# A change to a kernel

A Trainium2 kernel in raw Bass. Each change is traced through the code before it is run; then its result is given, and at the end why.

## The inputs

From the reference program:

~~~python
kernel_name = 'mk_sandwich_d1_jaxref_r4_a9de32'
_drawn_inputs = setup_inputs
def setup_inputs(seed: int=0):
    np.random.seed(seed)
    _w = jnp.asarray
    def _L0_attn_setup():
        import jax, jax.numpy as jnp
        import numpy as np
        B, S, D, H = (2, 512, 512, 16)
        HD = D // H
        SCALE = 1.0 / np.sqrt(D).astype(np.float32)
        key = jax.random.key(seed)
        k1, k2, k3 = jax.random.split(key, 3)
        x = jax.random.normal(k1, (B, S, D), dtype=jnp.float32)
        W_qkv = jax.random.normal(k2, (3 * D, D), dtype=jnp.float32) * (1.0 / np.sqrt(D))
        W_proj = jax.random.normal(k3, (D, D), dtype=jnp.float32) * (1.0 / np.sqrt(D))
        return {'x': x, 'W_qkv': W_qkv, 'W_proj': W_proj}
    _L0_attn_in = _L0_attn_setup()
    def _L0_ffn_setup():
        import jax, jax.numpy as jnp
        import numpy as np
        B, S, D = (2, 512, 512)
        MOE_D = 352
        E = 16
        K = 6
        ALPHA = 0.001
        def _moe_forward(x, gate_w, w_gate, w_up, w_down):
            b, s, d = x.shape
            T = b * s
            h = x.reshape(T, d)
            logits = h @ gate_w.T
            scores = jax.nn.softmax(logits.astype(jnp.float32), axis=-1)
            topk_w, topk_idx = jax.lax.top_k(scores, K)
            cw = jnp.zeros((T, E), jnp.float32)
            cw = cw.at[jnp.arange(T)[:, None], topk_idx].add(topk_w)
            y = jnp.zeros((T, d), x.dtype)
            for e in range(E):
                g = h @ w_gate[e].T
                u = h @ w_up[e].T
                out = jax.nn.silu(g) * u @ w_down[e].T
                y = y + cw[:, e:e + 1].astype(x.dtype) * out
            counts = jnp.sum(jax.nn.one_hot(topk_idx.reshape(b, s * K), E, dtype=jnp.float32), axis=1)
            ce = counts * (E / (s * K))
            scores_bse = scores.reshape(b, s, E)
            aux = jnp.mean(jnp.sum(ce * scores_bse.mean(axis=1), axis=1)) * ALPHA
            return (y.reshape(b, s, d), aux)
        key = jax.random.key(seed)
        ks = jax.random.split(key, 5)
        sd = 1.0 / np.sqrt(D)
        sm = 1.0 / np.sqrt(MOE_D)
        return {'x': jax.random.normal(ks[0], (B, S, D), jnp.float32), 'gate_w': jax.random.normal(ks[1], (E, D), jnp.float32) * sd, 'w_gate': jax.random.normal(ks[2], (E, MOE_D, D), jnp.float32) * sd, 'w_up': jax.random.normal(ks[3], (E, MOE_D, D), jnp.float32) * sd, 'w_down': jax.random.normal(ks[4], (E, D, MOE_D), jnp.float32) * sm}
    _L0_ffn_in = _L0_ffn_setup()
    _d = {'L0_attn_x': _L0_attn_in['x'], 'L0_attn_W_qkv': _L0_attn_in['W_qkv'], 'L0_attn_W_proj': _L0_attn_in['W_proj'], 'L0_ffn_gate_w': _L0_ffn_in['gate_w'], 'L0_ffn_w_gate': _L0_ffn_in['w_gate'], 'L0_ffn_w_up': _L0_ffn_in['w_up'], 'L0_ffn_w_down': _L0_ffn_in['w_down']}
    _x0 = _d['L0_attn_x']
    _d['L0_attn_x'] = jax.random.normal(jax.random.fold_in(jax.random.key(seed), 1), (1, 2048, 512), dtype=_x0.dtype)
    del _x0
    return _d
def setup_inputs(seed=0):
    import zlib
    import numpy as np
    out = dict(_drawn_inputs(seed))
    spreads = {}
    factors = {}
    for name, (base, spread) in spreads.items():
        noise = np.random.default_rng([zlib.crc32(name.encode()), seed]).standard_normal(out[name].shape)
        drawn = base * np.exp(spread * noise) if base else spread * noise
        out[name] = jnp.asarray(drawn.astype(out[name].dtype))
    for name, factor in factors.items():
        out[name] = (out[name] * factor).astype(out[name].dtype)
    return out
~~~

## The kernel

This version passes the check below. Parts that the changes do not touch are left out, as marked.

~~~python
from contextlib import ExitStack
import numpy as np
import concourse.bass as bass
from concourse import mybir
F32 = mybir.dt.float32
F32R = mybir.dt.float32r
ALU = mybir.AluOpType
ACT = mybir.ActivationFunctionType
AX_X = mybir.AxisListType.X
P = 128
T, D, H = 2048, 512, 16
HD = D // H
E, F, TOPK = 16, 352, 6
KC = D // P
NT = T // P
NB = 512
NTB = T // NB
EPS = 1e-5
SCALE = float(1.0 / np.sqrt(D))
# ... lines 20 to 95 left out
def embed_qkv(nc, ctx, space, x_dram, wqkv_dram, rows, v_all, ident, ln_consts, qk_dram, multi, stack1, early_landed,
              head0_max_landed, parked, masks):
    sb = lambda n, s, d: space.enter_context(nc.sbuf_tensor(n, s, d))
    pb = lambda n, s: space.enter_context(nc.psum_tensor(n, s, F32))
# ... lines 100 to 439 left out
def attention(nc, ctx, rows, v_all, ident, qk_dram, multi, stack1, early_landed, head0_max_landed, parked, masks, flat, wproj_dram,
              wgate_dram, wproj_landed, units, spent):
    sb = lambda n, s, d: ctx.enter_context(nc.sbuf_tensor(n, s, d))
    pb = lambda n, s: ctx.enter_context(nc.psum_tensor(n, s, F32))
# ... lines 444 to 509 left out
        assert [s.num for s in spent] == list(range(spent[0].num, spent[0].num + len(spent)))
# ... lines 511 to 565 left out
    def act_part(act):
# ... lines 567 to 577 left out
        def head(h, p, visit, first, last):
            for t, (j, kp, c0) in enumerate(S_TILES):
# ... lines 580 to 587 left out
                nc.scalar.activation(prob[:, t % RING, :, c0:NB], sp_[:, t % 2, :, c0:NB], ACT.Exp,
                                     scale=SCALE).then_inc(prob_ready, 1)
# ... lines 590 to 662 left out
    def pe_part(pe):
# ... lines 664 to 710 left out
        def scores(h, p, t):
# ... lines 712 to 714 left out
            for b in range(2):
# ... lines 716 to 721 left out
                if diagonal:
                    mask = mask_k[:, :] if b and not skipped else mask_k[:, P:2 * P]
# ... lines 724 to 800 left out
F16 = mybir.dt.float16
SLOTS = T // P
FORCED = 3
STAGED = 2
TILES = (T * TOPK + E * (P - 1)) // P
QUADS = -(-(T * TOPK // P - FORCED - 3 * E) // 4)
DOUBLES = (TILES - 4 * QUADS - E - FORCED) // 2
SINGLES = TILES - 4 * QUADS - 2 * DOUBLES - FORCED
assert SINGLES >= E
KINDS = ((4, 0, QUADS), (2, QUADS, QUADS + DOUBLES), (1, QUADS + DOUBLES, QUADS + DOUBLES + SINGLES))
# ... lines 811 to 828 left out
STRIDE = SLOTS + 1
NO_SLOT = E * STRIDE
WINDOW = (E - TOPK + 1) * STRIDE
HCH = ((0, 128), (128, 128), (256, 96))
W_PARTS = tuple((c * 2 * F, (c + 1) * 2 * F) for c in range(KC)) + tuple((GU + c * D, GU + (c + 1) * D) for c in range(3))
GU_PARTS = KC
NP = len(W_PARTS)
CODE_BIT = 65536
KIND_AT = 32
# ... lines 838 to 841 left out
HOT_RING = 4
EDGES_POOL = (10, 13)
EDGE_ITEMS = [(s, k) for s in range(NT) if s not in EDGES_POOL for k in range(TOPK)]
# ... lines 845 to 858 left out
def split_plan():
    front, back = [{t: [] for t in range(TILES)} for _ in range(2)]
    for b in range(STAGED, BLOCKS):
        f, n, after_one = FIRST[b - 1], SIZE[b - 1], SIZE[b - 2] == 1
        for i in range(NP):
# ... lines 864 to 867 left out
            elif n == 1:
                (front[f] if 2 <= i < GU_PARTS else back[f + (1 if i >= GU_PARTS else -1)]).append((b, i))
            elif i < GU_PARTS:
# ... lines 871 to 875 left out
assert ([q for t in range(TILES) for q in FRONT_SPLITS[t] + BACK_SPLITS[t]] ==
        [(b, i) for b in range(STAGED, BLOCKS) for i in range(NP)])
def shared_space(ctx, nc, big, parts):
    with ExitStack() as inner:
        small = [inner.enter_context(nc.sbuf_tensor(*part)) for part in parts]
    return small, [ctx.enter_context(nc.sbuf_tensor(*one)) for one in big]
def layer_stage(nc, embed, attend, attended, x_dram, wproj_landed, w_dram, h_dram, acc_dram, list_dram, chosen_dram, out_dram, rows, flat, ident, ln_consts):
    with ExitStack() as ctx:
        sb = lambda n, s, d: ctx.enter_context(nc.sbuf_tensor(n, s, d))
        pb = lambda n, s: ctx.enter_context(nc.psum_tensor(n, s, F32))
        sem = lambda n: ctx.enter_context(nc.semaphore(n))
# ... lines 887 to 889 left out
        ((x_in, branch, cw, spare_id, token_iota,
          scratch, ones16, before16, lane_iota, edge_iota, zero16), (w_raw[1],)) = shared_space(ctx, nc, (("m_w_raw1", [P, WCOLS], F32),), (
              ("p_x_in", [P, 4, D], F32), ("p_branch", [P, 2, D], F32), ("r_cw", [P, NT, E], F32),
              ("c_spare_id", [P, 1], F32), ("c_token", [P, NT], F32),
              ("c_scratch", [P, P], F32), ("c_ones16", [P, P], F16), ("c_before16", [P, P], F16),
              ("c_lane", [P, P], F16), ("c_edge", [P, NO_SLOT], F16),
              ("c_zero16", [P, P], F16)))
        (p_at_hi, p_at_lo, zeros, turned_in, half, empty), (w_hi[1],) = shared_space(ctx, nc, (("m_w_hi1", [P, WCOLS], F32R),), (
            ("p_at_hi", [P, 2, KC, P], F32R), ("p_at_lo", [P, 2, KC, P], F32R), ("p_zeros", [P, HROW], F32),
            ("r_turned_in", [E, 4 * P], F32), ("r_half", [P, NO_SLOT], F32), ("r_empty", [P, NO_SLOT], F32)))
        (p_w_hi, p_w_lo), (w_lo[1],) = shared_space(ctx, nc, (("m_w_lo1", [P, WCOLS], F32R),), (
            ("p_w_hi", [P, KC, D], F32R), ("p_w_lo", [P, KC, D], F32R)))
        w_raw[0], w_hi[0], w_lo[0] = sb("m_w_raw0", [P, WCOLS], F32), sb("m_w_hi0", [P, WCOLS], F32R), sb("m_w_lo0", [P, WCOLS], F32R)
        ((codes, code_int, lane_int, lane_f, mask, earlier, top, total, in_batch, found, unused, rows_of, rows_int, whole_rows, free_rows,
          taken, ends, col_part, col_sum, past_sum, lead, ones_row, block_rows, skip, not_past, first_row),
         (gathered,)) = shared_space(ctx, nc, (("gathered", [P, 4, HROW], F32),), (
             ("r_codes", [P, NT, 8], F32), ("r_code_int", [P, NT, 8], I32), ("r_lane_int", [P, NT, 8], I32),
             ("r_lane_f", [P, NT, 8], F32), ("r_mask", [P, NT, E], F16), ("r_earlier", [P, len(BATCHES) + 1, E], F16),
             ("r_top", [P, NT, 1], F32), ("r_total", [P, NT, 1], F32), ("r_in_batch", [P, E], F32), ("t_found", [P, NO_SLOT - 1], F32), ("r_unused", [P, 592], F32),
             ("t_rows_of", [P, E], F32), ("t_rows_int", [P, E], I32), ("t_whole_rows", [P, E], I32), ("t_free_rows", [P, E], I32),
             ("t_taken", [P, E], F32), ("t_ends", [P, 3, E + 1], F32),
             ("t_col_part", [P, E], F32), ("t_col_sum", [P, 1], F32), ("t_past_sum", [P, 1], F32), ("c_lead", [P, E], F32),
             ("c_ones_row", [P, E], F32), ("c_block_rows", [P, 1], F32), ("c_skip", [P, 3, E], F32),
             ("t_not_past", [P, E + 1], F32), ("t_first_row", [P, E], F32)))
        (hn,), (y_out,) = shared_space(ctx, nc, (("m_y_out", [P, 4, D], F32),), (("p_hn", [P, 4, D], F32),))
        (edge_hot, best, logits), (late,) = shared_space(ctx, nc, (("m_late", [P, 7, D], F32),), (
            ("r_edge_hot", [P, HOT_RING, TOPK, WINDOW], F16), ("r_best", [P, NT, 8], F32), ("r_logits", [P, NT, E], F32)))
        (lane_hot, scores, rest, code), (gate, act_f, at_hi, at_lo) = shared_space(ctx, nc, (
            ("m_gate", [P, 2, F], F32), ("m_act", [P, 2, F], F32), ("m_at_hi", [P, 2, 3, P], F32R), ("m_at_lo", [P, 2, 3, P], F32R)), (
            ("r_lane_hot", [P, HOT_RING, TOPK, P], F16), ("r_scores", [P, NT, E + 2], F32), ("r_rest", [P, NT, E + 2], F32),
            ("r_code", [P, NT, E], F32)))
        ids = sb("list_ids", [P, NO_SLOT + 4], I32)
        expert_of, column_of = sb("expert_of", [P, 1], I32), sb("column_of", [P, 1], I32)
        chosen_of = sb("chosen_of", [P, E], F32)
# ... lines 924 to 927 left out
        (ht,), (ht_hi, ht_lo) = shared_space(ctx, nc, (("m_ht_hi", [P, 2, KC, P], F32R), ("m_ht_lo", [P, 2, KC, P], F32R)), (
# ... lines 929 to 938 left out
        list_ps = pb("p_list_ps", [P, NB])
# ... lines 940 to 953 left out
        cw_ready, mask_ready, rank_ready, earlier_ready = sem("p_cw_ready"), sem("p_mask_ready"), sem("p_rank_ready"), sem("p_earlier_ready")
        code_ready, coded, listed = sem("p_code_ready"), sem("p_coded"), sem("p_listed")
        lane_done, edge_act, edge_dve, edge_pool = (sem(f"p_{n}") for n in ("lane_done", "edge_act", "edge_dve", "edge_pool"))
        halved, chosen_stored, chosen_landed = sem("p_halved"), sem("p_chosen_stored"), sem("p_chosen_landed")
# ... lines 958 to 964 stand in the diff
        ht_ready, ht_hi_done, ht_lo_done = sem("m_ht_ready"), sem("m_ht_hi_done"), sem("m_ht_lo_done")
        picked_done, share_done = sem("m_picked_done"), sem("m_share_done")
        g_ready, u_ready, gate_done, act_done = sem("m_g_ready"), sem("m_u_ready"), sem("m_gate_done"), sem("m_act_done")
        at_ready, at_hi_done, at_lo_done = sem("m_at_ready"), sem("m_at_hi_done"), sem("m_at_lo_done")
# ... lines 969 to 975 left out
        block = ctx.enter_context(nc.Block())
# ... lines 977 to 980 left out
        def splits_before(b):
            return (b - STAGED) * NP
        def first_in_block(t):
            return t == FIRST[BLOCK_OF[t]]
        def table_entry(table, b):
            at = next(KIND_AT * k + ENTRY[b] - lo for k, (n, lo, hi) in enumerate(KINDS) if lo <= ENTRY[b] < hi)
            return table[at:at + 1, 0:1]
        def window(k):
            return slice((TOPK - 1 - k) * STRIDE, (TOPK - 1 - k) * STRIDE + WINDOW)
        def row_id(t):
            b = BLOCK_OF[t]
            if b < FORCED:
                return ids[:, b * STRIDE:b * STRIDE + 1]
# ... lines 994 to 1009 left out
        def wait_summed(eng, t):
            if t in POOL_SUMS:
                eng.wait_ge(pool_summed, POOL_SUMS.index(t) + 1)
            else:
                eng.wait_ge(pe_summed, PE_SUMS.index(t) + 1)
# ... lines 1015 to 1017 left out
        def _(sp):
# ... lines 1019 to 1025 left out
            for t in range(LOGITS_IN[-1] + 3):
# ... lines 1027 to 1033 left out
                if t in ZERO_AT:
                    h = ZERO_AT.index(t)
# ... lines 1036 to 1038 left out
                    if h == 0:
                        sp.dma_start(h_dram[T:T + P, :], zeros[:]).then_inc(cleared, 16)
                        sp.wait_ge(wexp_lo_done, NP)
                        sp.dma_start(w_raw[0][:], w_dram[1]).then_inc(wexp_landed, 16)
                for b, (lo, hi) in enumerate(BATCHES):
# ... lines 1044 to 1047 left out
            def load_gate_up(b):
                e = sp.value_load(table_entry(expert_of, b), min_val=0, max_val=E - 1)
                sp.dma_start(raw_of(b)[:, 0:GU], w_dram[bass.ds(e, 1), :, 0:GU].rearrange("a p n -> (a p) n")
                             ).then_inc(gu_landed[b % 2], 16)
                return e
            def load_down(b, e):
                sp.dma_start(raw_of(b)[:, GU:WCOLS], w_dram[bass.ds(e, 1), :, GU:WCOLS].rearrange("a p n -> (a p) n")
                             ).then_inc(down_landed[b % 2], 16)
# ... lines 1056 to 1062 stand in the diff
            sp.wait_ge(h_landed[1], 16)
            for a, z, landed in ((0, GU, gu_landed), (GU, WCOLS, down_landed)):
                sp.dma_start(w_raw[1][:, a:z], w_dram[STAGED, :, a:z]).then_inc(landed[STAGED % 2], 16)
            sp.wait_ge(tables, TABLES)
            sp.wait_ge(ids_stored, 16)
            fetch_ids(FORCED)
            for kind, (size, lo, hi) in enumerate(KINDS):
                sp.dma_start(chosen_dram[lo:hi, :], chosen_of[KIND_AT * kind:KIND_AT * kind + hi - lo, :]).then_inc(chosen_stored, 16)
            for b in range(FORCED + 1, FORCED + AHEAD):
                fetch_ids(b)
            sp.wait_ge(chosen_stored, 16 * len(KINDS))
            sp.dma_start(chosen[:, 0:LISTED, :], chosen_dram.unsqueeze(0).to_broadcast([P, LISTED, E])).then_inc(chosen_landed, 16)
            sp.wait_ge(wexp_lo_done, 2 * NP)
            load_down(3, load_gate_up(3))
            for b in range(STAGED, BLOCKS):
                if b >= FORCED and b + AHEAD < BLOCKS:
                    done = b + AHEAD - ID_RING
                    if done >= FORCED:
# ... lines 1081 to 1083 left out
                if b + 2 < BLOCKS:
                    sp.wait_ge(w_lo_done, splits_before(b) + GU_PARTS)
                    e = load_gate_up(b + 2)
                    sp.wait_ge(w_lo_done, splits_before(b) + NP)
# ... lines 1088 to 1090 left out
            sp.dma_start(late[:], sum_rows(1, 8, NT - 1)).then_inc(folded[1], 16)
# ... lines 1092 to 1104 left out
        def _(pool):
# ... lines 1106 to 1112 left out
            def constants():
# ... lines 1114 to 1123 left out
                for kind, (size, lo, hi) in enumerate(KINDS):
                    pool.wait_ge(made, 10 + kind)
# ... lines 1126 to 1130 left out
                nc.gpsimd.memset(not_past[:], 0.0).then_inc(made, 1)
                nc.gpsimd.memset(first_row[:], 0.0).then_inc(made, 1)
                nc.gpsimd.memset(ends[:, :, 0:1], 0.0).then_inc(made, 1)
                nc.gpsimd.memset(chosen[:, LISTED:BLOCKS, :], 0.0).then_inc(made, 1)
                constant(earlier[:, 0, :], pattern=[[STRIDE, E]], base=1 - CODE_BIT // P)
                nc.gpsimd.iota(ids[:, NO_SLOT - 1:NO_SLOT + 4], pattern=[[0, 5]], base=T, channel_multiplier=1).then_inc(made, 1)
                pool.wait_ge(made, CONSTANTS - 2 - FORCED)
# ... lines 1138 to 1143 left out
            def inverse_deviation(t, which):
# ... lines 1145 to 1148 left out
                nc.gpsimd.tensor_tensor(p_veps[:, which], p_mv[:, which, j, 1:2], ln_consts[:, 0:1], ALU.add).then_inc(p_norm[which], 1)
                nc.gpsimd.tensor_scalar(p_minus[:, which], p_mv[:, which, j, 0:1], -1.0, None, ALU.mult).then_inc(p_norm[which], 1)
# ... lines 1151 to 1157 left out
            for t in range(NT + 1):
# ... lines 1159 to 1162 left out
                if t < NT:
                    pool.wait_ge(branch_ready, t + 1)
                    pool.wait_ge(x_landed[t % 4], 16 * (t // 4 + 1))
                    nc.gpsimd.tensor_tensor(rows[:, t, :], branch[:, t % 2, :], x_in[:, t % 4, :], ALU.add).then_inc(x1_ready, 1)
            for s in EDGES_POOL:
                pool.wait_ge(coded, BATCH_OF[s] + 1)
                pool.wait_ge(listed, s - HOT_RING + 1)
                for k in range(TOPK):
                    nc.gpsimd.tensor_scalar(edge_hot[:, s % HOT_RING, k, :], edge_iota[:, window(k)], codes[:, s, k:k + 1], 2.0,
                                            ALU.is_le, ALU.mult).then_inc(edge_pool, 1)
            def gather(t):
                b = BLOCK_OF[t]
                if b >= FORCED and first_in_block(t):
                    pool.wait_ge(ids_landed[b % ID_RING], 16 * ((b - FORCED) // ID_RING + 1))
# ... lines 1177 to 1203 left out
            def add_loaded(t):
                pool.wait_ge(acc_summed[LAST_LOAD_OF[t]], 16)
                nc.gpsimd.tensor_tensor(final_tile(t), final_tile(t), last_tiles(t, t + 1)[:, 0, :], ALU.add).then_inc(pool_summed, 1)
# ... lines 1207 to 1220 left out
        def _(act):
            def attention_high(t):
# ... lines 1223 to 1225 left out
                nc.scalar.activation(p_at_hi[:, t % 2].rearrange("p c q -> p (c q)"), at_ps2[:, t % 2, :],
                                     ACT.Copy).then_inc(p_at_hi_done, 1)
# ... lines 1228 to 1230 left out
            nc.scalar.activation(p_w_hi[:, 0], w_proj[:, 0, :], ACT.Copy).then_inc(p_w_hi_done, 1)
            attention_high(0)
            for c in range(1, KC):
                nc.scalar.activation(p_w_hi[:, c], w_proj[:, c, :], ACT.Copy).then_inc(p_w_hi_done, 1)
            last_output()
            def static_split(b, i):
                a, z = W_PARTS[i]
                act.wait_ge(wexp_landed, 16 * (b + 1))
                nc.scalar.activation(w_hi[b][:, a:z], w_raw[0][:, a:z], ACT.Copy).then_inc(wexp_hi_done, 1)
            edged = [0]
            def edges(count):
                for s, k in EDGE_ITEMS[edged[0]:edged[0] + count]:
                    if k == 0:
                        act.wait_ge(coded, BATCH_OF[s] + 1)
                        if s >= HOT_RING:
                            act.wait_ge(listed, s - HOT_RING + 1)
                    nc.scalar.activation(edge_hot[:, s % HOT_RING, k, :], edge_iota[:, window(k)], ACT.Sign,
                                         bias=codes[:, s, k:k + 1], scale=JUST_UNDER).then_inc(edge_act, 1)
                edged[0] += count
            def scaled_branch(s):
# ... lines 1251 to 1253 left out
                nc.scalar.activation(branch[:, s % 2, :], prj[:, s % 2, :], ACT.Identity, bias=p_shift[:, 0, s % 2],
                                     scale=p_rstd[:, 0, s % 2]).then_inc(branch_ready, 1)
            def scaled_rows(s):
# ... lines 1257 to 1260 left out
                nc.scalar.activation(hn[:, s % 4, :], rows[:, s, :], ACT.Identity, bias=p_shift[:, 1, s % 2],
                                     scale=p_rstd[:, 1, s % 2]).then_inc(hn_ready, 1)
            def copy_normal(s):
# ... lines 1264 to 1266 left out
                nc.scalar.activation(ht[:, s % 2].rearrange("p c q -> p (c q)"), ht_ps[:], ACT.Copy).then_inc(p_ht_copied, 1)
            def copy_logits(b):
# ... lines 1269 to 1272 left out
                nc.scalar.activation(turned_in[:, 0:(hi - lo) * P], logit_ps[0:E, 0:(hi - lo) * P],
                                     ACT.Copy).then_inc(logits_copied, 1)
            def exponentials(b):
                lo, hi = BATCHES[b]
                act.wait_ge(shifted, b + 1)
                nc.scalar.activation(logits[:, lo:hi], logits[:, lo:hi], ACT.Exp).then_inc(exp_done, 1)
# ... lines 1279 to 1307 left out
            copy_normal(NT - 1)
            edges(5)
            copy_logits(3)
            edges(2)
# ... lines 1312 to 1322 stand in the diff
                act.wait_ge(ht_ready, t + 1)
                if t >= 2:
                    act.wait_ge(u_ready, t - 1)
                nc.scalar.activation(ht_hi[:, t % 2].rearrange("p c q -> p (c q)"), ht_ps[:], ACT.Copy).then_inc(ht_hi_done, 1)
# ... lines 1327 to 1331 left out
            def hidden_high(t):
# ... lines 1333 to 1335 left out
                nc.scalar.activation(at_hi[:, t % 2].rearrange("p c q -> p (c q)"), at_ps[:, 0:3 * P],
                                     ACT.Copy).then_inc(at_hi_done, 1)
            def weigh(t):
# ... lines 1339 to 1342 left out
                nc.scalar.activation(y_out[:, t % 4, :], yp[t % 2], ACT.Copy, scale=share[:, t % 4, 0:1]).then_inc(y_done, 1)
            def split(b, i):
                a, z = W_PARTS[i]
                act.wait_ge((gu_landed if i < GU_PARTS else down_landed)[b % 2], raw_landed(b))
                act.wait_ge(u_ready if i < GU_PARTS else y_ready, FIRST[b - 1])
                nc.scalar.activation(w_hi[b % 2][:, a:z], raw_of(b)[:, a:z], ACT.Copy).then_inc(w_hi_done, 1)
# ... lines 1349 to 1363 left out
            for q in range(NT // 4):
# ... lines 1365 to 1369 left out
                nc.scalar.activation(minus[:, t], act_sum[:, t], ACT.Copy, scale=-1.0 / D).then_inc(act_var, 1)
# ... lines 1371 to 1373 left out
                nc.scalar.activation(veps[:, t], act_square[:, t], ACT.Copy, scale=1.0 / D, bias=EPS).then_inc(act_var, 1)
# ... lines 1375 to 1379 left out
        def _(dve):
            def attention_low(t):
                dve.wait_ge(p_at_hi_done, t + 1)
                nc.vector.tensor_tensor(p_at_lo[:, t % 2].rearrange("p c q -> p (c q)"), at_ps2[:, t % 2, :],
                                        f32(p_at_hi[:, t % 2]).rearrange("p c q -> p (c q)"),
                                        ALU.subtract).then_inc(p_at_lo_done, 1)
            def weight_low(c, lo, raw, hi):
                dve.wait_ge(p_w_hi_done, c + 1)
                nc.vector.tensor_tensor(lo, raw, f32(hi), ALU.subtract).then_inc(p_w_lo_done, 1)
            def static_low(b, i):
                a, z = W_PARTS[i]
                dve.wait_ge(wexp_hi_done, b * NP + i + 1)
                nc.vector.tensor_tensor(w_lo[b][:, a:z], w_raw[0][:, a:z], f32(w_hi[b][:, a:z]),
                                        ALU.subtract).then_inc(wexp_lo_done, 1)
# ... lines 1394 to 1397 left out
            def route_first(b):
# ... lines 1399 to 1407 left out
                nc.vector.tensor_tensor(logits[:, tiles], raw, top[:, tiles].to_broadcast([P, n, E]),
                                        ALU.subtract).then_inc(shifted, 1)
            def route_rest(b):
# ... lines 1411 to 1429 left out
                nc.vector.tensor_scalar(mask[:, tiles], rest[:, tiles, 0:E], 0.0, None, ALU.is_lt).then_inc(mask_ready, 1)
# ... lines 1431 to 1434 left out
                nc.vector.tensor_tensor(cw[:, tiles], scores[:, tiles, 0:E], mask[:, tiles], ALU.mult).then_inc(cw_ready, 1)
# ... lines 1436 to 1438 left out
                nc.vector.tensor_tensor(earlier[:, b + 1, :], earlier[:, b, :], in_batch[:], ALU.add).then_inc(earlier_ready, 1)
            def code_batch(b):
# ... lines 1441 to 1443 left out
                nc.vector.scalar_tensor_tensor(code[:, tiles], mask[:, tiles], float(CODE_BIT),
                                               rank_ps[:, 0:n * E].rearrange("p (t e) -> p t e", t=n),
                                               ALU.mult, ALU.add).then_inc(code_ready, 1)
# ... lines 1447 to 1454 left out
                nc.vector.tensor_copy(lane_f[:, tiles], lane_int[:, tiles]).then_inc(coded, 1)
            laned = [0]
            def lanes(count):
                for s, k in LANE_ITEMS[laned[0]:laned[0] + count]:
                    if k == 0:
                        dve.wait_ge(coded, BATCH_OF[s] + 1)
                        if s >= HOT_RING:
                            dve.wait_ge(listed, s - HOT_RING + 1)
                    nc.vector.tensor_scalar(lane_hot[:, s % HOT_RING, k, :], lane_iota[:], lane_f[:, s, k:k + 1],
                                            token_iota[:, s:s + 1], ALU.is_equal, ALU.mult).then_inc(lane_done, 1)
# ... lines 1465 to 1481 left out
            for t in range(NT):
# ... lines 1483 to 1495 left out
                for i in SPLIT_AT.get(t, ()):
                    static_low(0, i)
# ... lines 1498 to 1510 left out
            code_batch(3)
            lanes(len(LANE_ITEMS) - laned[0])
            listing = [0]
            def then_table(ins):
# ... lines 1515 to 1525 stand in the diff
            then_table(nc.vector.tensor_scalar(free_rows[:], rows_int[:], -P, None, ALU.bitwise_and))
            for kind, (size, lo, hi) in enumerate(KINDS):
                here, n = slice(KIND_AT * kind, KIND_AT * kind + hi - lo), size * P
                if size > 1:
                    then_table(nc.vector.tensor_scalar(whole_rows[:], free_rows[:], -n, None, ALU.bitwise_and))
                then_table(nc.vector.tensor_tensor_scan(ends[:, kind, 1:E + 1], ones_row[:], (whole_rows if size > 1 else free_rows)[:],
                                                        0.0, ALU.mult, ALU.add))
                if size > 1:
                    then_table(nc.vector.tensor_scalar(ends[:, kind, 1:E + 1], ends[:, kind, 1:E + 1], float((hi - lo) * n), None,
                                                       ALU.min))
                    then_table(nc.vector.tensor_tensor(taken[:], ends[:, kind, 1:E + 1], ends[:, kind, 0:E], ALU.subtract))
# ... lines 1537 to 1553 stand in the diff
                    dve.wait_ge(y_done, t - 3)
                if t == FIRST[FORCED]:
                    dve.wait_ge(chosen_landed, 16)
                nc.vector.tensor_tensor(picked[:, t % 4, :], gathered[:, t % 4, D:HROW], chosen[:, ENTRY[BLOCK_OF[t]], :],
                                        ALU.mult).then_inc(picked_done, 1)
# ... lines 1559 to 1561 left out
                nc.vector.tensor_tensor(ht_lo[:, t % 2].rearrange("p c q -> p (c q)"), ht_ps[:],
                                        f32(ht_hi[:, t % 2]).rearrange("p c q -> p (c q)"),
                                        ALU.subtract).then_inc(ht_lo_done, 1)
                dve.wait_ge(picked_done, t + 1)
                nc.vector.reduce_sum(share[:, t % 4, :], picked[:, t % 4, :], AX_X).then_inc(share_done, 1)
            def hidden_low(t):
# ... lines 1568 to 1570 left out
                nc.vector.tensor_tensor(at_lo[:, t % 2].rearrange("p c q -> p (c q)"), at_ps[:, 0:3 * P],
                                        f32(at_hi[:, t % 2]).rearrange("p c q -> p (c q)"),
                                        ALU.subtract).then_inc(at_lo_done, 1)
            def times_gate(t):
# ... lines 1575 to 1578 left out
                nc.vector.tensor_tensor(act_f[:, t % 2, :], up[:, 0:F], gate[:, t % 2, :], ALU.mult).then_inc(act_done, 1)
            def low(b, i):
                a, z = W_PARTS[i]
                dve.wait_ge(w_hi_done, splits_before(b) + i + 1)
                nc.vector.tensor_tensor(w_lo[b % 2][:, a:z], raw_of(b)[:, a:z], f32(w_hi[b % 2][:, a:z]),
# ... lines 1584 to 1590 stand in the diff
                    low(b, i)
                if t:
                    hidden_low(t - 1)
                if t + 1 < TILES:
# ... lines 1595 to 1602 left out
            def statistics(q):
                by_dve = slice(4 * q, 4 * q + BY_ACT)
# ... lines 1605 to 1611 left out
                nc.vector.tensor_scalar(minus[:, by_dve], mv[:, by_dve, 0:1], -1.0, None, ALU.mult)
                nc.vector.tensor_scalar(veps[:, by_dve], mv[:, by_dve, 1:2], EPS, None, ALU.add).then_inc(veps_done, 1)
            statistics(0)
            for q in range(NT // 4):
# ... lines 1616 to 1618 left out
                for t in range(4 * q, 4 * q + 4):
                    dve.wait_ge(centred, t + 1)
                    nc.vector.scalar_tensor_tensor(rows[:, t, :], final_tile(t), rstd[:, t, 0:1], rows[:, t, :],
                                                   ALU.mult, ALU.add).then_inc(out_ready, 1)
        @block.tensor
        def _(pe):
# ... lines 1625 to 1672 left out
            def rank(b):
# ... lines 1674 to 1681 left out
                nc.tensor.matmul(spread, ones16[:], earlier[:, b:b + 1, :].to_broadcast([P, n, E]), start=True,
                                 stop=False, skip_group_check=True)
                for s in range(n - 1):
                    nc.tensor.matmul(spread[:, s + 1:n], ones16[:], mask[:, lo + s:lo + s + 1, :].to_broadcast([P, n - 1 - s, E]),
# ... lines 1686 to 1707 stand in the diff
            for t in range(NT):
                if t + 1 < NT:
                    turn_attention(t + 1)
                for b in range(len(BATCHES)):
# ... lines 1712 to 1723 left out
                if t in LISTS_AT:
                    list_tokens(LISTS_AT[t])
# ... lines 1726 to 1728 left out
            list_tokens(6)
            router_logits(NT - 2)
            turn_normal(NT - 1)
            list_tokens(7)
            router_logits(NT - 1)
            list_tokens(8)
            turn_logits(3)
            list_tokens(9)
            list_tokens(10)
            rank(3)
# ... lines 1739 to 1746 stand in the diff
                if t:
                    pe.wait_ge(ht_lo_done, t)
                for c in range(KC):
                    last = nc.tensor.transpose(ht_ps[:, c * P:(c + 1) * P], gathered[:, t % 4, c * P:(c + 1) * P], ident[:])
                last.then_inc(ht_ready, 1)
            def hidden(t, m, bank, ready):
                w, b = BLOCK_OF[t] % 2, BLOCK_OF[t]
                for c in range(KC):
                    if first_in_block(t) and bank is gp:
                        if b < STAGED:
                            pe.wait_ge(wexp_lo_done, b * NP + c + 1)
                        else:
                            pe.wait_ge(w_lo_done, splits_before(b) + c + 1)
                    cols = slice(c * 2 * F + m * F, c * 2 * F + (m + 1) * F)
# ... lines 1761 to 1763 left out
            def turn_hidden(t):
# ... lines 1765 to 1769 left out
                for c, (f0, n) in enumerate(HCH):
                    last = nc.tensor.transpose(at_ps[0:n, c * P:(c + 1) * P], act_f[:, t % 2, f0:f0 + n], ident[:])
                last.then_inc(at_ready, 1)
            def down(t):
# ... lines 1774 to 1777 left out
                if first_in_block(t):
                    b = BLOCK_OF[t]
                    if b < STAGED:
                        pe.wait_ge(wexp_lo_done, (b + 1) * NP)
                    else:
                        pe.wait_ge(w_lo_done, splits_before(b) + NP)
# ... lines 1784 to 1802 left out
            pe.wait_ge(tables, TABLES)
# ... lines 1804 to 1820 left out
def build_layer(nc, x, wqkv, wproj, wgate, wexp, out):
# ... lines 1822 to 1828 left out
    with ExitStack() as ctx:
# ... lines 1830 to 1832 left out
        with nc.sbuf_tensor("multi", [P, 2, T], F32R) as multi:
            pass
        flat = ctx.enter_context(nc.sbuf_tensor("multi_raw", [P, 2 * T], F32))
        early_landed = [ctx.enter_context(nc.semaphore(f"early_landed{p}")) for p in range(2)]
        head0_max_landed = ctx.enter_context(nc.semaphore("head0_max_landed"))
        wproj_landed = ctx.enter_context(nc.semaphore("wproj_landed"))
# ... lines 1839 to 1873 left out
~~~

## The check

Each version is built for the chip and then run in the instruction-level simulator with its race detector on. The run must end, and the outputs must be finite and agree with the reference within bounds. A version can fail by a data race, a semaphore race, a deadlock, NaN or inf, wrong values, a read of memory that it has not written, or a refusal by the build. The simulator fills memory that was never written with NaN and refuses most reads of bytes that still belong to an earlier tile.

## Change 1, to the kernel above

~~~diff
--- before.py
+++ after.py
@@ -958,7 +958,8 @@
         ids_made, ids_stored = sem("p_ids_made"), sem("p_ids_stored")
         counted, tables = sem("p_counted"), sem("p_tables")
         CONSTANTS = 23 + FORCED
-        TABLES = 30
+        TABLES = 32
+        FIXED = (FORCED - 1) * STRIDE + 1
         gu_landed, down_landed = [[sem(f"m_{n}_landed{i}") for i in range(2)] for n in ("gu", "down")]
         w_hi_done, w_lo_done = sem("m_w_hi_done"), sem("m_w_lo_done")
         ids_landed, h_landed = [sem(f"m_ids_landed{i}") for i in range(ID_RING)], [sem(f"m_h_landed{i}") for i in range(4)]
@@ -1056,7 +1057,7 @@
             def fetch_ids(b):
                 col, n = sp.value_load(table_entry(column_of, b), min_val=0, max_val=NO_SLOT), max(SIZE[b], 2)
                 sp.dma_start(row_ids[:, b % ID_RING, 0:n], list_dram[:, bass.ds(col, n)]).then_inc(ids_landed[b % ID_RING], 16)
-            sp.wait_ge(ids_made, 1)
+            sp.wait_ge(ids_made, 2)
             sp.dma_start(list_dram, ids[:]).then_inc(ids_stored, 16)
             sp.wait_ge(x1_ready, NT)
             sp.wait_ge(cw_stored, 16 * len(BATCHES))
@@ -1312,11 +1313,12 @@
             exponentials(3)
             edges(len(EDGE_ITEMS) - edged[0])
             act.wait_ge(listed, NT)
-            nc.scalar.activation(half[:], list_ps[:, 0:NO_SLOT], ACT.Copy, scale=0.5).then_inc(halved, 1)
+            nc.scalar.activation(half[:, 0:FIXED + 1], list_ps[:, 0:FIXED + 1], ACT.Copy, scale=0.5).then_inc(halved, 1)
+            nc.scalar.activation(half[:, FIXED + 1:NO_SLOT], list_ps[:, FIXED + 1:NO_SLOT], ACT.Copy, scale=0.5).then_inc(halved, 1)
             act.wait_ge(cleared, 48)
             act.wait_ge(proj_ready, NT)
             act.wait_ge(p_at_lo_done, NT)
-            act.wait_ge(ids_made, 1)
+            act.wait_ge(ids_made, 2)
             for i in range(NP):
                 static_split(1, i)
             def high_part(t):
@@ -1515,11 +1517,13 @@
                 listing[0] += 1
                 ins.then_inc(tables, 1)
                 dve.wait_ge(tables, listing[0])
-            dve.wait_ge(halved, 1)
-            then_table(nc.vector.scalar_tensor_tensor(found[:], list_ps[:, 0:NO_SLOT - 1], 0.5, half[:, 1:NO_SLOT],
-                                                      ALU.mult, ALU.subtract))
-            then_table(nc.vector.tensor_scalar(empty[:, 0:NO_SLOT - 1], found[:], 0.0, spare_id[:, 0:1], ALU.is_equal, ALU.mult))
-            nc.vector.scalar_tensor_tensor(ids[:, 0:NO_SLOT - 1], found[:], -1.0, empty[:, 0:NO_SLOT - 1], ALU.add, ALU.add).then_inc(ids_made, 1)
+            for n, (lo, hi) in enumerate(((0, FIXED), (FIXED, NO_SLOT - 1))):
+                dve.wait_ge(halved, n + 1)
+                then_table(nc.vector.scalar_tensor_tensor(found[:, lo:hi], list_ps[:, lo:hi], 0.5, half[:, lo + 1:hi + 1],
+                                                          ALU.mult, ALU.subtract))
+                then_table(nc.vector.tensor_scalar(empty[:, lo:hi], found[:, lo:hi], 0.0, spare_id[:, 0:1], ALU.is_equal, ALU.mult))
+                nc.vector.scalar_tensor_tensor(ids[:, lo:hi], found[:, lo:hi], -1.0, empty[:, lo:hi], ALU.add, ALU.add
+                                               ).then_inc(ids_made, 1)
             dve.wait_ge(counted, 1)
             then_table(nc.vector.tensor_tensor(rows_of[:], rank_ps[:, 0:E], lead[:], ALU.add))
             then_table(nc.vector.tensor_scalar(rows_int[:], rows_of[:], 0.0, None, ALU.max))
@@ -1537,17 +1541,18 @@
                     then_table(nc.vector.tensor_tensor(skip[:, kind + 1, :], skip[:, kind, :], taken[:], ALU.add))
                     then_table(nc.vector.tensor_tensor(free_rows[:], free_rows[:], taken[:], ALU.subtract))
                 then_table(nc.vector.tensor_scalar(not_past[here, :], ends[here, kind, :], block_rows[here, 0:1], None, ALU.is_le))
-            then_table(nc.vector.reduce_sum(past_sum[:], not_past[:, 1:E + 1], AX_X))
-            then_table(nc.vector.tensor_scalar(expert_of[:], past_sum[:], float(E - 1), None, ALU.min))
-            for kind, (size, lo, hi) in enumerate(KINDS):
-                here = slice(KIND_AT * kind, KIND_AT * kind + hi - lo)
-                then_table(nc.vector.scalar_tensor_tensor(first_row[here, :], skip[here, kind, :], block_rows[here, 0:1],
-                                                          ends[here, kind, 0:E], ALU.add, ALU.subtract))
-            then_table(nc.vector.tensor_tensor(chosen_of[:], not_past[:, 0:E], not_past[:, 1:E + 1], ALU.subtract))
-            then_table(nc.vector.tensor_tensor(col_part[:], chosen_of[:], first_row[:], ALU.mult))
-            then_table(nc.vector.reduce_sum(col_sum[:], col_part[:], AX_X))
-            then_table(nc.vector.tensor_scalar(column_of[:], col_sum[:], 1.0 / P, float(NO_SLOT), ALU.mult, ALU.add))
-            assert listing[0] == TABLES, listing
+            def finish_tables():
+                then_table(nc.vector.reduce_sum(past_sum[:], not_past[:, 1:E + 1], AX_X))
+                then_table(nc.vector.tensor_scalar(expert_of[:], past_sum[:], float(E - 1), None, ALU.min))
+                for kind, (size, lo, hi) in enumerate(KINDS):
+                    here = slice(KIND_AT * kind, KIND_AT * kind + hi - lo)
+                    then_table(nc.vector.scalar_tensor_tensor(first_row[here, :], skip[here, kind, :], block_rows[here, 0:1],
+                                                              ends[here, kind, 0:E], ALU.add, ALU.subtract))
+                then_table(nc.vector.tensor_tensor(chosen_of[:], not_past[:, 0:E], not_past[:, 1:E + 1], ALU.subtract))
+                then_table(nc.vector.tensor_tensor(col_part[:], chosen_of[:], first_row[:], ALU.mult))
+                then_table(nc.vector.reduce_sum(col_sum[:], col_part[:], AX_X))
+                then_table(nc.vector.tensor_scalar(column_of[:], col_sum[:], 1.0 / P, float(NO_SLOT), ALU.mult, ALU.add))
+                assert listing[0] == TABLES, listing
             def low_part(t):
                 dve.wait_ge(h_landed[t % 4], 16 * (t // 4 + 1))
                 if t >= 4:
@@ -1584,7 +1589,10 @@
                                         ALU.subtract).then_inc(w_lo_done, 1)
             nc.vector.memset(at_ps[:, 2 * P:3 * P], 0.0).then_inc(hidden_cleared, 1)
             low_part(0)
-            for i in range(NP):
+            for i in range(GU_PARTS):
+                static_low(1, i)
+            finish_tables()
+            for i in range(GU_PARTS, NP):
                 static_low(1, i)
             for t in range(TILES):
                 for b, i in FRONT_SPLITS[t]:
@@ -1686,22 +1694,25 @@
                                      start=False, stop=False, skip_group_check=True)
                 nc.tensor.matmul(spread, before16[:], mask[:, lo:hi, :], start=False, stop=True,
                                  skip_group_check=True).then_inc(rank_ready, 1)
+            def list_one(s, k):
+                pe.wait_ge(lane_done, TOPK * s + k + 1)
+                if s in EDGES_POOL:
+                    pe.wait_ge(edge_pool, TOPK * EDGES_POOL.index(s) + k + 1)
+                else:
+                    pe.wait_ge(edge_act, EDGE_ITEMS.index((s, k)) + 1)
+                return nc.tensor.matmul(list_ps[:, window(k)], lane_hot[:, s % HOT_RING, k, :], edge_hot[:, s % HOT_RING, k, :],
+                                        start=False, stop=s == NT - 1 and k == TOPK - 1, skip_group_check=True)
             def list_tokens(s):
-                if s < NT - 1:
-                    pe.wait_ge(lane_done, TOPK * (s + 1))
+                pe.wait_ge(lane_done, TOPK * (s + 1))
                 if s in EDGES_POOL:
                     pe.wait_ge(edge_pool, TOPK * (EDGES_POOL.index(s) + 1))
-                elif s < NT - 1:
+                else:
                     pe.wait_ge(edge_act, EDGE_ITEMS.index((s, TOPK - 1)) + 1)
                 if s == 0:
                     nc.tensor.matmul(list_ps[:, 0:NO_SLOT], zero16[:], edge_iota[:], start=True, stop=False, skip_group_check=True)
                 for k in range(TOPK):
-                    if s == NT - 1:
-                        pe.wait_ge(lane_done, TOPK * s + k + 1)
-                        pe.wait_ge(edge_act, EDGE_ITEMS.index((s, k)) + 1)
                     last = nc.tensor.matmul(list_ps[:, window(k)], lane_hot[:, s % HOT_RING, k, :],
-                                            edge_hot[:, s % HOT_RING, k, :], start=False,
-                                            stop=s == NT - 1 and k == TOPK - 1, skip_group_check=True)
+                                            edge_hot[:, s % HOT_RING, k, :], start=False, stop=False, skip_group_check=True)
                 last.then_inc(listed, 1)
             turn_attention(0)
             last_values()
@@ -1739,8 +1750,21 @@
             pe.wait_ge(code_ready, len(BATCHES))
             pe.wait_ge(earlier_ready, len(BATCHES))
             nc.tensor.matmul(rank_ps[:, 0:E], ones16[:], earlier[:, len(BATCHES), :], start=True, stop=True).then_inc(counted, 1)
-            for s in (11, 12, 14, 13, 15):
-                list_tokens(s)
+            list_tokens(11)
+            list_tokens(12)
+            for k in range(4):
+                list_one(13, k)
+            for k in range(TOPK):
+                list_one(14, k)
+            for k in range(2):
+                list_one(15, k)
+            list_one(13, 4)
+            for k in range(2, 4):
+                list_one(15, k)
+            list_one(13, 5)
+            for k in range(4, TOPK):
+                last = list_one(15, k)
+            last.then_inc(listed, 3)
             def turn_rows(t):
                 pe.wait_ge(h_landed[t % 4], 16 * (t // 4 + 1))
                 pe.wait_ge(p_ht_copied, NT)
~~~

### Trace

1. Hunks in diff order.
 - `TABLES` goes from 30 to 32, and `FIXED = (FORCED - 1) * STRIDE + 1` is new.
 - SP's wait before `list_dram` is stored becomes `ids_made` 2.
 - The ACT `half` copy from `list_ps` becomes two copies, two `halved` increments; ACT's wait before `static_split(1, i)` becomes `ids_made` 2.
 - DVE computes `found`, `empty` and `ids` in two column ranges.
 - The table tail becomes `finish_tables()`, called after `low_part(0)` and four `static_low(1, i)`.
 - PE gains `list_one`; `list_tokens` loses its s = 15 case.
 - PE interleaves s = 13, 14, 15 and ends with `then_inc(listed, 3)`.

2. Constants. STRIDE = 17, NO_SLOT = 272, FIXED = 2*17+1 = 35. The old code had two `then_table` calls for `found` and `empty`; the loop has four. 30 + 2 = 32, and the tail keeps its calls, so the assert holds.

3. Column ranges. ACT copy 1 writes `half[:, 0:36]`, copy 2 writes `half[:, 36:272]`. DVE trip 0 (0 to 35) reads `half[:, 1:36]` after `halved` 1. Trip 1 (35 to 271) reads `half[:, 36:272]` after `halved` 2. Every read column is written, the ranges of `ids` are disjoint and cover 0 to 270. SBUF values close.

4. PE list. Do the counts of `listed` still serve the ring? The largest ring wait is s = 15: 15 - 4 + 1 = 12, met after `list_tokens(11)`. `list_tokens(12)` gives 13, and the final increment of 3 gives 16 = NT. No wait asks for 14 or 15 by the printed ring formula. Every one of k = 0..5 is issued for 13, 14 and 15. Stop is set only at s = 15, k = 5, the last issued. `list_one(13, k)` waits `edge_pool` 6*1+k+1, from 7 to 12; the pool makes twelve. The Trainium skill's page on TensorE says matmuls complete in program order, so one increment on the last covers all three tokens. This closes.

5. PSUM at the split copy. `list_ps = pb("p_list_ps", [P, NB])` is 512 fp32, 2048 bytes per partition, one bank. ACT waits `listed` 16 and issues the two reads:
 `half[:, 0:FIXED + 1], list_ps[:, 0:FIXED + 1]` with `then_inc(halved, 1)`, then `list_ps[:, FIXED + 1:NO_SLOT]` with another.
 DVE in trip 0 does `dve.wait_ge(halved, n + 1)` with n = 0, then reads `list_ps[:, lo:hi]`, columns 0 to 34. Does anything keep this DVE read away from ACT's second read? `halved` = 1 comes from copy 1 only. ACT has no wait between its copies; DVE asks for 2 only in trip 1. So ACT reads columns 36 to 271 while DVE reads 0 to 34, on all 128 partitions of one bank. The Trainium skill's PSUM page says that ACT and DVE on one bank and quadrant at once raise a collision, reads against reads and disjoint columns included. Before the change, one copy finished before DVE read. This is an unordered bank access.

6. Aliasing of `found`. It lies under `gathered` [P, 4, HROW]. `gathered[:, t % 4, D:HROW]` is multiplied by `chosen[..., E]`, so HROW = 512 + 16 = 528 and a slot is 2112 bytes. Small parts in order: four of 512 bytes reach 2048, `mask` 2560, `earlier` 5*16*2 = 160 gives 2720, `top` 2784, `total` 2848, `in_batch` 2912, `found` 271*4 = 1084 gives 3996. Slot 1 covers 2112 to 4224, so `found` sits in slot 1.
 Columns 35 to 270 of `found` are written and read in trip 1, after `ids_made` reached 1. The first three forced tiles use ids columns 0, 17 and 34, just the part finished in trip 0. The diff alters no pool wait, and no wait above 1 on `ids_made` could have passed before. If the pool's gather waits on `ids_made`, `gather(1)` may write slot 1 while DVE still works on `found`. The pool's lines 1177 to 1203 are left out, so this one rests partly on an unseen wait. SP and ACT were raised to 2, which does protect `half` and `empty` under `w_hi[1]`.

7. Moved tables. Do gathers overwrite `ends`, `not_past`, `skip`, `first_row` before `finish_tables()`? `unused` is 592*4 = 2368 bytes, from about 3996 to about 6364. Slot 3 starts at 6336, so all later parts, about 1052 bytes, lie in slot 3. `gather(3)` belongs to block 3 and waits `ids_landed`, filled by SP's `fetch_ids(FORCED)` behind `sp.wait_ge(tables, TABLES)`. Tiles 0 to 2 do not touch slot 3. That closes.

8. Waiting cycle. `static_low(1, i)` needs `wexp_hi_done` from ACT's `static_split(1, i)`, which needs `ids_made` 2, already given, and `wexp_landed` 32, loaded by SP behind `wexp_lo_done` NP from the earlier splits. No tables are needed there. `low_part(0)` needs PE's `turn_rows(0)` through the transposed rows. PE has `pe.wait_ge(tables, TABLES)`; whether `turn_rows(0)` is issued before it lies in left-out lines. If it stands after, DVE, PE and the tables would wait on one another. The printed lines do not decide this, so the suspicion stays open and is not counted as found.

9. Weighing. The list, constants and column ranges hold. The bank conflict of step 5 stands on printed lines alone and comes earliest in the run: nothing orders ACT's second read of `list_ps` against DVE's first. The `found` overlap in step 6 would be the same kind of fault a moment later. The possible cycle of step 8 would be met later still. The forecast is a race report, with some doubt over whether a read against a read in one bank is reported.

Verdict before the run: it fails with a data race (chance of passing: 27 in 100).

### Result

The version failed with a data race.

~~~text
PsumBankConflict: PSUM bank conflict (core 0): DVE READ(p_list_ps) and the earlier Activation READ(p_list_ps) both use PSUM bank 7, partitions 0-31, and nothing orders them: the earlier instruction is Activation instruction #835 and engine DVE is only synchronized with Activation instructions through #834.
Prior Instruction I-5493 : ACT Activation out=[dt.float32@r_half_set+36:[[272, 128], [1, 236]]] in=[dt.float32@p_list_ps_set+36:[[512, 128], [1, 236]], 0, 0.5, 0] func=ActivationFunctionType.Copy  update:S[p_halved]++1
Current Instruction I-9579 : DVE TensorScalarPtr wait:S[p_halved]>=1 out=[dt.float32@t_found_set:[[271, 128], [1, 35]]] in=[dt.float32@p_list_ps_set:[[512, 128], [1, 35]], 0.5, dt.float32@r_half_set+1:[[272, 128], [1, 35]]] op0=AluOpType.mult reverse0=False op1=AluOpType.subtract reverse1=False apply_transpose=False is_tensor_scalar_addr=False is_scalar_tensor_tensor=True is_tensor_tensor_scan=False negate_second_output=False  update:S[p_tables]++1
  F
~~~

## Trying a fix

Step 5 found it: ACT #835 is its second copy, columns 36 to 271; DVE's 35-column read waits only for `halved` 1, hence #834. The copy must await that read's `tables` 1. Step 6's `found` likely races with `gather(1)`; results in `half` avoid it.

~~~diff
--- before.py
+++ after.py
@@ -1315,4 +1315,5 @@
             act.wait_ge(listed, NT)
             nc.scalar.activation(half[:, 0:FIXED + 1], list_ps[:, 0:FIXED + 1], ACT.Copy, scale=0.5).then_inc(halved, 1)
+            act.wait_ge(tables, 1)
             nc.scalar.activation(half[:, FIXED + 1:NO_SLOT], list_ps[:, FIXED + 1:NO_SLOT], ACT.Copy, scale=0.5).then_inc(halved, 1)
             act.wait_ge(cleared, 48)
@@ -1520,8 +1521,8 @@
             for n, (lo, hi) in enumerate(((0, FIXED), (FIXED, NO_SLOT - 1))):
                 dve.wait_ge(halved, n + 1)
-                then_table(nc.vector.scalar_tensor_tensor(found[:, lo:hi], list_ps[:, lo:hi], 0.5, half[:, lo + 1:hi + 1],
+                then_table(nc.vector.scalar_tensor_tensor(half[:, lo + 1:hi + 1], list_ps[:, lo:hi], 0.5, half[:, lo + 1:hi + 1],
                                                           ALU.mult, ALU.subtract))
-                then_table(nc.vector.tensor_scalar(empty[:, lo:hi], found[:, lo:hi], 0.0, spare_id[:, 0:1], ALU.is_equal, ALU.mult))
-                nc.vector.scalar_tensor_tensor(ids[:, lo:hi], found[:, lo:hi], -1.0, empty[:, lo:hi], ALU.add, ALU.add
+                then_table(nc.vector.tensor_scalar(empty[:, lo:hi], half[:, lo + 1:hi + 1], 0.0, spare_id[:, 0:1], ALU.is_equal, ALU.mult))
+                nc.vector.scalar_tensor_tensor(ids[:, lo:hi], half[:, lo + 1:hi + 1], -1.0, empty[:, lo:hi], ALU.add, ALU.add
                                                ).then_inc(ids_made, 1)
             dve.wait_ge(counted, 1)
~~~

The bank's reads now alternate: ACT, DVE, ACT, DVE. `tables` 1 needs only `halved` 1, so no cycle arises, and counts stay at 32 and 2. The in-place ranges of `half`, 1 to 35 and 36 to 271, are disjoint, and `ids_made` 2 guards them from `w_hi[1]`. The place of PE's `tables` wait relative to `turn_rows(0)` is unseen, so a deadlock remains possible. Chance of passing: 77 in 100.

The patched version passed the check.

The pass confirms that `act.wait_ge(tables, 1)` cures the bank conflict; the patched version was not run on a chip. It gives up only the overlap of ACT's second copy with DVE's first read, which was the fault. The `found` edit rests on a guess at the left-out pool wait and no run tested it alone, so it is not proven. `t_found` is still allocated but no longer used in the table code. The feared deadlock did not occur in the simulator.

## Why change 1 failed

The deciding rule is the one that the Trainium skill's PSUM page gives: accesses by two different engines must be ordered per bank and quadrant, reads against reads and disjoint columns included. The kernel before the change had one copy and one increment, so ACT had finished reading before DVE began.

The results on a chip can be wrong too: that page measured ScalarE-read against VectorE-read as a collision error with mostly wrong data. This kernel was not run on one.

The trace in hindsight. The forecast of a race was right, and step 5 decided it: its pair, columns and missing wait are those that the simulator reported. Step 6's recount of the bytes holds, but its race rests on the left-out pool wait, and no message names it, so it remains likely at most. The patched version keeps these results in `half`, so it does not have that overlap. Step 8 rested on left-out lines; the pass settles that the simulator meets no such cycle, as the patch leaves the order of `turn_rows(0)`, PE's `tables` wait and `finish_tables()` alone. The message removes the last step's doubt whether a read against a read in one bank is reported, and the pass bears out steps 3 and 4, the column ranges and the list order, in the simulator.

To carry over. When one PSUM read is split so that another engine may start after the first part, check that the remaining part on the same bank and quadrant is ordered against that engine's read, even where both only read disjoint columns. Check too whether a scratch tile that is now used after an early increment lies under a buffer which that increment may release.
